# # Attention pipeline reschedule: score lookahead raised to four with exponent lookahead of three, new slot tables for projection and weighted-value jobs, and reordered per-slot work on SP, ACT, DVE and PE

A Trainium2 kernel in raw Bass, reviewed for correctness before it was run.

## The reference

~~~python
import numpy as np
import jax
import jax.numpy as jnp
def _softmax(x, axis=-1):
    return jax.nn.softmax(x, axis=axis)
def _gelu(x):
    return jax.nn.gelu(x, approximate=True)
def _silu(x):
    return jax.nn.silu(x)
def _sigmoid(x):
    return jax.nn.sigmoid(x)
def _layernorm(x, axis=-1, eps=1e-05):
    m = jnp.mean(x, axis=axis, keepdims=True)
    v = jnp.var(x, axis=axis, keepdims=True)
    return (x - m) / jnp.sqrt(v + eps)
def _scatter_add(tgt, idx, src, axis=0):
    return tgt.at[idx].add(src)
def _segment_sum(src, seg, n):
    return jax.ops.segment_sum(src, seg, n)
kernel_name = 'mk_prb_d1_jaxref_r8_d592c9'
def setup_inputs(seed: int=0):
    np.random.seed(seed)
    _w = jnp.asarray
    def _L0_attn_setup():
        import jax, jax.numpy as jnp
        import numpy as np
        EMB, HEADS, HIDDEN = (128, 16, 64)
        BS, N = (2, 256)
        key = jax.random.key(seed)
        ks = jax.random.split(key, 7)
        s_in = 1.0 / np.sqrt(EMB)
        s_u = 1.0 / np.sqrt(HEADS * HIDDEN)
        return {'x': jax.random.normal(ks[0], (BS, N, EMB), dtype=jnp.float32), 'w_q': jax.random.uniform(ks[1], (EMB, HEADS * HIDDEN), jnp.float32, -s_in, s_in), 'w_k': jax.random.uniform(ks[2], (EMB, HEADS * HIDDEN), jnp.float32, -s_in, s_in), 'w_v': jax.random.uniform(ks[3], (EMB, HEADS * HIDDEN), jnp.float32, -s_in, s_in), 'w_u': jax.random.uniform(ks[4], (HEADS * HIDDEN, EMB), jnp.float32, -s_u, s_u), 'b_u': jax.random.uniform(ks[5], (EMB,), jnp.float32, -s_u, s_u)}
    _L0_attn_in = _L0_attn_setup()
    def _L0_ffn_setup():
        import jax, jax.numpy as jnp
        import numpy as np
        B, S, H, F, E, K = (4, 512, 128, 512, 8, 2)
        LN_EPS = 1e-05
        key = jax.random.key(seed)
        kx, kr, k1, k2 = jax.random.split(key, 4)
        x = jax.random.normal(kx, (B, S, H), dtype=jnp.float32)
        gamma = jnp.ones((H,), jnp.float32)
        beta = jnp.zeros((H,), jnp.float32)
        Wr = jax.random.normal(kr, (H, E), jnp.float32) * 0.02
        br = jnp.zeros((E,), jnp.float32)
        W1 = jax.random.normal(k1, (E, H, F), jnp.float32) * (1.0 / np.sqrt(H))
        b1 = jnp.zeros((E, F), jnp.float32)
        W2 = jax.random.normal(k2, (E, F, H), jnp.float32) * (1.0 / np.sqrt(F))
        b2 = jnp.zeros((E, H), jnp.float32)
        return {'x': x, 'gamma': gamma, 'beta': beta, 'Wr': Wr, 'br': br, 'W1': W1, 'b1': b1, 'W2': W2, 'b2': b2}
    _L0_ffn_in = _L0_ffn_setup()
    _d = {'L0_attn_x': _L0_attn_in['x'], 'L0_attn_w_q': _L0_attn_in['w_q'], 'L0_attn_w_k': _L0_attn_in['w_k'], 'L0_attn_w_v': _L0_attn_in['w_v'], 'L0_attn_w_u': _L0_attn_in['w_u'], 'L0_attn_b_u': _L0_attn_in['b_u'], 'L0_ffn_gamma': _L0_ffn_in['gamma'], 'L0_ffn_beta': _L0_ffn_in['beta'], 'L0_ffn_Wr': _L0_ffn_in['Wr'], 'L0_ffn_br': _L0_ffn_in['br'], 'L0_ffn_W1': _L0_ffn_in['W1'], 'L0_ffn_b1': _L0_ffn_in['b1'], 'L0_ffn_W2': _L0_ffn_in['W2'], 'L0_ffn_b2': _L0_ffn_in['b2']}
    _x0 = _d['L0_attn_x']
    _d['L0_attn_x'] = jax.random.normal(jax.random.fold_in(jax.random.key(seed), 1), (4, 1024, 128), dtype=_x0.dtype)
    del _x0
    return _d
def reference(L0_attn_x, L0_attn_w_q, L0_attn_w_k, L0_attn_w_v, L0_attn_w_u, L0_attn_b_u, L0_ffn_gamma, L0_ffn_beta, L0_ffn_Wr, L0_ffn_br, L0_ffn_W1, L0_ffn_b1, L0_ffn_W2, L0_ffn_b2):
    def _L0_attn_ref(x, w_q, w_k, w_v, w_u, b_u):
        import jax, jax.numpy as jnp
        import numpy as np
        EMB, HEADS, HIDDEN = (128, 16, 64)
        BS, N = (2, 256)
        bs, n, emb = x.shape
        h, hd = (HEADS, HIDDEN)
        q = (x @ w_q).reshape(bs, n, h, hd)
        k = (x @ w_k).reshape(bs, n, h, hd)
        v = (x @ w_v).reshape(bs, n, h, hd)
        scale = 1.0 / jnp.sqrt(jnp.asarray(hd, dtype=x.dtype))
        q = q * scale
        k = k * scale
        dot = jnp.einsum('bqhd,bkhd->bhqk', q, k)
        causal = jnp.tril(jnp.ones((n, n), dtype=bool))
        dot = jnp.where(causal, dot, jnp.asarray(-jnp.inf, dtype=dot.dtype))
        att = jax.nn.softmax(dot, axis=-1)
        out = jnp.einsum('bhqk,bkhd->bqhd', att, v).reshape(bs, n, h * hd)
        return out @ w_u + b_u
    def _L0_ffn_ref(x, gamma, beta, Wr, br, W1, b1, W2, b2):
        import jax, jax.numpy as jnp
        import numpy as np
        B, S, H, F, E, K = (4, 512, 128, 512, 8, 2)
        LN_EPS = 1e-05
        residual = x
        mu = jnp.mean(x, axis=-1, keepdims=True)
        var = jnp.var(x, axis=-1, keepdims=True)
        xn = (x - mu) * jax.lax.rsqrt(var + LN_EPS) * gamma + beta
        probs = jax.nn.softmax(xn @ Wr + br, axis=-1)
        scores, idx = jax.lax.top_k(probs, K)
        def expert_fn(w):
            W1_e, b1_e, W2_e, b2_e = w
            return jax.nn.relu(xn @ W1_e + b1_e) @ W2_e + b2_e
        full = jax.lax.map(expert_fn, (W1, b1, W2, b2))
        full = jnp.moveaxis(full, 0, 2)
        c = jnp.einsum('ef,efh->eh', jax.nn.relu(b1), W2) + b2
        c_total = c.sum(axis=0)
        sel_full = jnp.take_along_axis(full, idx[..., None], axis=2)
        c_sel = c[idx]
        output = jnp.sum(scores[..., None] * (sel_full - c_sel + c_total), axis=2)
        return residual + output
    x = L0_attn_x
    xn = _layernorm(x, axis=-1)
    x = x + _L0_attn_ref(xn, L0_attn_w_q, L0_attn_w_k, L0_attn_w_v, L0_attn_w_u, L0_attn_b_u) + _L0_ffn_ref(xn, L0_ffn_gamma, L0_ffn_beta, L0_ffn_Wr, L0_ffn_br, L0_ffn_W1, L0_ffn_b1, L0_ffn_W2, L0_ffn_b2)
    return x
_drawn_inputs = setup_inputs
def setup_inputs(seed=0):
    import zlib
    import numpy as np
    out = dict(_drawn_inputs(seed))
    spreads = {'L0_ffn_gamma': (1.0, 0.6),
     'L0_ffn_beta': (0.0, 0.413),
     'L0_ffn_br': (0.0, 0.1),
     'L0_ffn_b1': (0.0, 0.269),
     'L0_ffn_b2': (0.0, 0.27)}
    factors = {'L0_attn_w_q': 8.0,
     'L0_attn_w_k': 8.0,
     'L0_attn_w_v': 4.174,
     'L0_attn_w_u': 4.242,
     'L0_attn_b_u': 5.634}
    for name, (base, spread) in spreads.items():
        noise = np.random.default_rng([zlib.crc32(name.encode()), seed]).standard_normal(out[name].shape)
        drawn = base * np.exp(spread * noise) if base else spread * noise
        out[name] = jnp.asarray(drawn.astype(out[name].dtype))
    for name, factor in factors.items():
        out[name] = (out[name] * factor).astype(out[name].dtype)
    return out
~~~

## The kernel before

This version passed the check below.

Parts that the change does not touch are left out, as marked.

~~~python
from contextlib import ExitStack
import concourse.bass as bass
from concourse import mybir
F32 = mybir.dt.float32
F32R = mybir.dt.float32r
BF16 = mybir.dt.bfloat16
ALU = mybir.AluOpType
ACT = mybir.ActivationFunctionType
AX = mybir.AxisListType
P = 128
LN_EPS = 1e-5
MASKED = -3.0e38
def build(nc, x, w_q, w_k, w_v, w_u, b_u, gamma, beta, w_r, b_r, w_1, b_1, w_2, b_2, out):
    NB, N, E = x.shape
    HD = 64
    H = w_q.shape[1] // HD
    NX, _, F = w_1.shape
    TOK = NB * N
    NT = TOK // P
    TB = N // P
    BLK = 512
    NG = TOK // BLK
    GB = N // BLK
    TG = BLK // P
    FB = F // P
    PAIRS = H // 2
    STEPS = NB * PAIRS
    SLOTS = 2 * TB
    QK_SCALE = 1.0 / HD
# ... lines 30 to 32 left out
    gate_dram = nc.dram_tensor("gate_rows", (NX * NT, P), F32).ap()
    gate_rows = gate_dram.rearrange("(e t) p -> e (t p)", e=NX)
    WQKV, WALL = 6, 10
    wsplit_dram = nc.dram_tensor("split_weights", (PAIRS, P, WALL * P), F32).ap()
    with ExitStack() as ctx:
        def sem(name):
            return ctx.enter_context(nc.semaphore(name))
        def sb(scope, name, shape, dt=F32):
            return scope.enter_context(nc.sbuf_tensor(name, shape, dt))
# ... lines 42 to 100 left out
        kl = [sb(att, f"kl{h}", [P, N], F32R) for h in range(2)]
        vv = sb(att, "vv", [P, TB, 2, P], F32R)
        prb = sb(att, "prb", [P, 4, N])
        pT_hi = [sb(att, f"pT_hi{g}", [P, TG * (g + 1), BLK], F32R) for g in range(GB)]
        pT_lo = [sb(att, f"pT_lo{g}", [P, TG * (g + 1), BLK], F32R) for g in range(GB)]
        o_1 = sb(att, "o_1", [P, 2, N], F32R)
        o_2 = sb(att, "o_2", [P, 2, N], F32R)
        nmax = sb(att, "nmax", [P, 4])
# ... lines 109 to 112 left out
        ps = ctx.enter_context(nc.psum_tensor("ps", [P, 8, BLK], F32))
# ... lines 114 to 120 left out
        rowsT, rowsT_sb, b1_relu, corr = sem("rowsT"), sem("rowsT_sb"), sem("b1_relu"), sem("corr")
        xT_ready, xT_hi, xT_lo = sem("xT_ready"), sem("xT_hi"), sem("xT_lo")
        x2_ready, x2_f, x2_hi, x2_lo = sem("x2_ready"), sem("x2_f"), sem("x2_hi"), sem("x2_lo")
        routed, shifted, exped, gated_up, gT_ready, gT_sb, gT_out = (
            sem("routed"), sem("shifted"), sem("exped"), sem("gated_up"), sem("gT_ready"), sem("gT_sb"), sem("gT_out"))
        w_split, w_saved = sem("w_split"), [sem(f"w_saved{k}") for k in range(5)]
        ld_e, w_hi_done, w_lo_done = sem("ld_e"), sem("w_hi_done"), sem("w_lo_done")
        h_ready, h_relu, h_hi, h_lo = sem("h_ready"), sem("h_relu"), sem("h_hi"), sem("h_lo")
        y_ready, y_gated, y_added = sem("y_ready"), sem("y_gated"), sem("y_added")
        ld_qkv, ld_out = sem("ld_qkv"), sem("ld_out")
        aux_ready, aux_hi, aux_free = sem("aux_ready"), sem("aux_hi"), sem("aux_free")
        qk_in = [sem("qk_in_a"), sem("qk_in_b")]
        s_ready, max_done, exp_done, rec_done, norm_done = (
            sem("s_ready"), sem("max_done"), sem("exp_done"), sem("rec_done"), sem("norm_done"))
        t_ready, t_hi, t_free = sem("t_ready"), sem("t_hi"), sem("t_free")
        o_ready, o_hi, o_lo, o_dup = sem("o_ready"), sem("o_hi"), sem("o_lo"), [sem(f"o_dup{g}") for g in range(GB)]
        zeroed = sem("zeroed")
        ld_res, f_ready, f_done, stored = sem("ld_res"), sem("f_ready"), sem("f_done"), sem("stored")
        ENGINES = 5
        MADE = 7
        def meet(eng, k):
            eng.drain().then_inc(phase, 1)
            eng.wait_ge(phase, ENGINES * k)
        def chunks(i):
            return [(j, min(TG, i + 1 - j)) for j in range(0, i + 1, TG)]
        HEAD_CHUNKS = sum(len(chunks(i)) for i in range(TB))
        CHUNKS = 2 * HEAD_CHUNKS
        def chunk_no(s):
            return HEAD_CHUNKS * (s // TB) + sum(len(chunks(i)) for i in range(s % TB))
        AUX0 = 6
        AUX_AT = {0: "Y0", 3: "Q0", 4: "VT0", 5: "VT1", 6: "Q1", 7: "Y1", 8: "K0", 9: "K1", 12: "V0", 14: "V1"}
        AUX = len(AUX_AT)
        AUX_NO = {job: k for k, job in enumerate(AUX_AT.values())}
        PV_AT = {1: (1, 1, 0, 3), 2: (1, 1, 3, 5), 3: (1, 1, 5, 8),
                 TB - 3: (0, 0, 0, 2), TB - 2: (0, 0, 2, 4),
                 TB + 1: (0, 1, 0, 3), TB + 2: (0, 1, 3, 5), TB + 3: (0, 1, 5, 8),
                 2 * TB - 3: (1, 0, 0, 2), 2 * TB - 2: (1, 0, 2, 4)}
        PV_NO = {(1, 1): 0, (0, 0): 1, (0, 1): 2, (1, 0): 3}
        PT_BANK, O_BANK, AUX_BANK = 4, 6, 7
        ZEROED = 7
        AHEAD = 3
        def score_view(m, i):
            b = 2 * (m % 2)
            if i < TG:
                return ps[:, b, 0:P * (i + 1)]
            return ps[:, b:b + 2, 0:P * (i + 1) // 2]
        def prob_view(m, i):
            v = prb[:, m % 4, 0:P * (i + 1)]
            return v if i < TG else v.rearrange("p (a n) -> p a n", a=2)
        block = ctx.enter_context(nc.Block())
        @block.sync
        def _(sp):
            for c in range(NB):
                sp.dma_start(xs[:, TB * c:TB * (c + 1), :], x_t[:, TB * c:TB * (c + 1), :]).then_inc(ld_x[c], 16)
            sp.wait_ge(made, 1)
            sp.dma_start(rows[0:b2_row, :], b_1.rearrange("e (f p) -> (e f) p", p=P)).then_inc(ld_rows, 16)
            sp.dma_start(rows[b2_row:gamma_row, :], b_2).then_inc(ld_rows, 16)
            sp.dma_start(rows[gamma_row:gamma_row + 1, :], gamma.rearrange("(a e) -> a e", a=1)).then_inc(ld_rows, 16)
            sp.dma_start(rows[beta_row:beta_row + 1, :], beta.rearrange("(a e) -> a e", a=1)).then_inc(ld_rows, 16)
            sp.dma_start(rows[bu_row:bu_row + 1, :], b_u.rearrange("(a e) -> a e", a=1)).then_inc(ld_rows, 16)
            for k, w in enumerate((w_q, w_k, w_v)):
                sp.dma_start(w_raw[:, k, :], w).then_inc(ld_raw, 16)
            for half in range(2):
                sp.dma_start(u_raw[HD * half:HD * (half + 1), :, :],
                             w_u.rearrange("(h d) e -> d h e", d=HD)).then_inc(ld_raw, 16)
            sp.dma_start(w2_all[:, :, :], w_2.rearrange("e (f p) n -> p (e f) n", p=P)).then_inc(ld_w2, 16)
            sp.dma_start(wr_sb[:, :], w_r).then_inc(ld_wr, 16)
            sp.dma_start(br_sb[:, :], b_r.rearrange("(a e) -> a e", a=1).to_broadcast([P, NX])).then_inc(ld_wr, 16)
            w_pairs = wsplit_dram.rearrange("g p (s n) -> p g s n", n=P)
            for k in range(3):
                sp.wait_ge(w_split, 2 * (k + 1))
# ... lines 192 to 223 left out
            def load_qkv(pair):
                sp.dma_start(w_qkv[:, :, :].bitcast(F32),
                             wsplit_dram[bass.ds(pair, 1), :, 0:WQKV * P].rearrange("a p (s n) -> (a p) s n", n=P)
                             ).then_inc(ld_qkv, 16)
            def load_out(pair):
                sp.dma_start(w_out[:, :, :].bitcast(F32),
                             wsplit_dram[bass.ds(pair, 1), :, WQKV * P:WALL * P].rearrange(
                                 "a p (s n) -> (a p) s n", n=P)).then_inc(ld_out, 16)
            def spread_qk(h):
                src = slice(HD * h, HD * (h + 1))
                for dst, st in ((qq[h][0:HD], q_st[src, 0]), (qq[h][HD:P], q_st[src, 1]),
                                (kh[h][0:HD], k_st[src, 0]), (kh[h][HD:P], k_st[src, 0]),
                                (kl[h][0:HD], k_st[src, 1]), (kl[h][HD:P], k_st[src, 1])):
                    sp.dma_start(dst.bitcast(F32), st.bitcast(F32)).then_inc(qk_in[h], 16)
            def dup_o(h, g, k):
                sp.wait_ge(o_hi, k)
                sp.dma_start(o_2[HD:P, h, BLK * g:BLK * (g + 1)].bitcast(F32),
                             o_1[0:HD, h, BLK * g:BLK * (g + 1)].bitcast(F32)).then_inc(o_dup[g], 16)
            load_qkv(0)
            load_out(0)
            sp.wait_ge(aux_free, 4)
            spread_qk(0)
            spread_qk(1)
            sp.wait_ge(aux_ready, AUX0)
            load_qkv(1)
            sp.wait_ge(zeroed, ZEROED)
            dup_o(1, 0, 1)
            with sp.Fori(0, STEPS) as it:
                this_pair, after_next = sp.snap(it % PAIRS), sp.snap((it + 2) % PAIRS)
                dup_o(1, 1, it * 4 + 2)
                dup_o(0, 0, it * 4 + 3)
                sp.wait_ge(aux_ready, it * AUX + AUX0 + AUX_NO["Y1"] + 1)
                load_out(this_pair)
                sp.wait_ge(aux_free, it * AUX + AUX0 + AUX_NO["K1"] + 1)
                sp.wait_ge(s_ready, it * SLOTS + TB)
                spread_qk(0)
                dup_o(0, 1, it * 4 + 4)
                sp.wait_ge(s_ready, it * SLOTS + 2 * TB)
                spread_qk(1)
                dup_o(1, 0, it * 4 + 5)
                sp.wait_ge(aux_ready, it * AUX + AUX0 + AUX_NO["V1"] + 1)
                load_qkv(after_next)
            dup_o(1, 1, STEPS * 4 + 2)
            sp.dma_start(res[:, :, :], x_t).then_inc(ld_res, 16)
            for g in range(NG):
                sp.wait_ge(f_done, g + 1)
                sp.dma_start(out_t[:, TG * g:TG * (g + 1), :], res[:, TG * g:TG * (g + 1), :]).then_inc(stored, 16)
            sp.wait_ge(stored, 16 * NG)
            sp.wait_ge(ld_qkv, 16 * (STEPS + 2))
            sp.wait_ge(ld_out, 16 * (STEPS + 1))
            for h in range(2):
                sp.wait_ge(qk_in[h], 96 * (STEPS + 1))
        @block.gpsimd
        def _(pool):
            nc.gpsimd.memset(rows[:, :], 0.0).then_inc(made, 1)
            nc.gpsimd.memset(ident[:, :], 0.0).then_inc(made, 1)
            nc.gpsimd.memset(ident_bf[:, :], 0.0).then_inc(made, 1)
            nc.gpsimd.memset(causal[:, :], 0.0).then_inc(made, 1)
            pool.wait_ge(made, 4)
            for m in (ident, ident_bf):
                nc.gpsimd.affine_select(out=m[:, :], in_=m[:, :], compare_op=ALU.not_equal, fill=1.0,
                                        base=0, pattern=[[-1, P]], channel_multiplier=1).then_inc(made, 1)
            nc.gpsimd.affine_select(out=causal[:, :], in_=causal[:, :], compare_op=ALU.is_ge, fill=MASKED,
                                    base=0, pattern=[[-1, P]], channel_multiplier=1).then_inc(made, 1)
            def scale_rows(t, norm):
                for c in range(NB):
                    v = t[:, TB * c:TB * (c + 1), :]
                    pool.wait_ge(rstd_done, norm * NB + c + 1)
                    r = stat[:, norm, 4, TB * c:TB * (c + 1)].unsqueeze(2).to_broadcast([P, TB, P])
                    nc.gpsimd.tensor_tensor(v, v, r, ALU.mult).then_inc(normed, 1)
            def split(k, dst, hi_src):
                src = w_raw[:, k, :].rearrange("p (g n) -> p g n", n=P)
                nc.gpsimd.tensor_scalar(dst[:, :, 0, :], src, 1.0, 1.0, ALU.mult, ALU.mult).then_inc(w_split, 1)
# ... lines 297 to 353 left out
            meet(pool, 2)
            for t in (o_1[:, :, :], o_2[:, :, :], vv[:, :, :, :], pT_hi[1][:, :, :]):
                nc.gpsimd.memset(t.bitcast(F32), 0.0).then_inc(zeroed, 1)
            for t in (pT_hi[0], pT_lo[0]):
# ... lines 358 to 364 left out
            normalise(1, 1)
            with pool.Fori(0, STEPS):
                for s in range(SLOTS):
                    normalise(s + 2, (s + 2) % TB)
        @block.scalar
        def _(act):
            def square(t, norm):
                for c in range(NB):
                    v = slice(TB * c, TB * (c + 1))
                    act.wait_ge(centred, norm * NB + c + 1)
                    nc.scalar.activation(sq[:, v, :], t[:, v, :], ACT.Square).then_inc(squared, 1)
            def deviation(norm):
                for c in range(NB):
                    v = slice(TB * c, TB * (c + 1))
                    act.wait_ge(sd_done, (2 * norm) * NB + 2 * c + 1)
                    nc.scalar.activation(stat[:, norm, 3, v], stat[:, norm, 2, v], ACT.Sqrt).then_inc(sd_done, 1)
            square(xs, 0)
            deviation(0)
            square(xs2, 1)
            act.wait_ge(rowsT_sb, 1)
            for g in range(NG):
                act.wait_ge(xT_ready, g + 1)
                s = slice(BLK * g, BLK * (g + 1))
                nc.scalar.activation(acc[:, s], ps[:, g % 2, :], ACT.Identity, bias=cols[:, bu_row:bu_row + 1]
                                     ).then_inc(xT_hi, 1)
                nc.scalar.activation(xnT_hi[:, s], ps[:, g % 2, :], ACT.Copy).then_inc(xT_hi, 1)
                if g == 1:
                    deviation(1)
            for g in range(NG):
                act.wait_ge(x2_ready, g + 1)
                nc.scalar.activation(x2T[:, BLK * g:BLK * (g + 1)], ps[:, 2 + g % 2, :], ACT.Identity,
                                     scale=cols[:, gamma_row:gamma_row + 1],
                                     bias=cols[:, beta_row:beta_row + 1]).then_inc(x2_f, 1)
            act.wait_ge(shifted, 1)
            nc.scalar.activation(prob[:, :, :], logit[:, :, :], ACT.Exp).then_inc(exped, 1)
            meet(act, 1)
            def relu(m, parity, loads, reads):
                act.wait_ge(ld_e, loads)
                for f in range(FB):
                    act.wait_ge(h_ready, m * FB + f + 1)
                    if reads is not None:
                        act.wait_ge(h_lo, reads + f + 1)
                    nc.scalar.activation(hid[:, f, :], ps[:, f, :], ACT.Relu, bias=par[parity][:, f:f + 1]
                                         ).then_inc(h_relu, 1)
            relu(0, 0, 64, None)
            with act.Fori(0, NX // 2) as it:
                for u in range(2 * NG):
                    relu(it * (2 * NG) + u + 1, (u + 1) // NG % 2, it * 128 + 64 * ((u + 1) // NG + 1),
                         it * (2 * NG * FB) + u * FB)
            meet(act, 2)
            def exponent(m, i, count):
                act.wait_ge(max_done, count)
                nc.scalar.activation(prob_view(m, i), score_view(m, i), ACT.Exp,
                                     bias=nmax[:, m % 4:m % 4 + 1],
                                     accum_out=rsum[:, m % 4:m % 4 + 1]).then_inc(exp_done, 1)
            def stage_hi(st, half, scale, ready):
                act.wait_ge(aux_ready, ready)
                nc.scalar.activation(st[:, 0, BLK * half:BLK * (half + 1)], ps[:, AUX_BANK, :], ACT.Copy,
                                     scale=scale).then_inc(aux_hi, 1)
            def stage_v(half, ready):
                act.wait_ge(aux_ready, ready)
                nc.scalar.activation(v_st[:, BLK * half:BLK * (half + 1)], ps[:, AUX_BANK, :], ACT.Copy
                                     ).then_inc(aux_free, 1)
            for k in range(4):
                stage_hi(q_st if k < 2 else k_st, k % 2, QK_SCALE if k < 2 else 1.0, k + 1)
            for k in range(2):
                stage_v(k, 5 + k)
            for m in range(AHEAD):
                exponent(m, m, m + 1)
            with act.Fori(0, STEPS) as it:
                for s in range(SLOTS):
                    i, il, g = s % TB, s % TG, s % TB // TG
                    for c, (j, nj) in enumerate(chunks(i)):
                        act.wait_ge(t_ready, it * CHUNKS + chunk_no(s) + c + 1)
                        nc.scalar.activation(
                            pT_hi[g][:, j:j + nj, P * il:P * (il + 1)],
                            ps[:, PT_BANK + (chunk_no(s) + c) % 2, 0:P * nj].rearrange("p (j q) -> p j q", q=P),
                            ACT.Copy).then_inc(t_hi, 1)
                    exponent(s + AHEAD, (s + AHEAD) % TB, it * SLOTS + s + AHEAD + 1)
                    job = AUX_AT.get(s)
                    ready = it * AUX + AUX0 + AUX_NO.get(job, 0) + 1
                    if job in ("Q0", "Q1", "K0", "K1"):
                        if job == "Q0":
                            for h in range(2):
                                act.wait_ge(qk_in[h], it * 96 + 96)
                        stage_hi(q_st if job[0] == "Q" else k_st, int(job[1]), QK_SCALE if job[0] == "Q" else 1.0,
                                 ready)
                    if job in ("VT0", "VT1"):
                        act.wait_ge(aux_ready, ready)
                        j = TG * int(job[2])
                        nc.scalar.activation(
                            vv[:, j:j + TG, :, 0:HD],
                            ps[:, AUX_BANK, :].rearrange("p (j h d) -> p j h d", h=2, d=HD),
                            ACT.Copy).then_inc(aux_hi, 1)
                    if job in ("V0", "V1"):
                        stage_v(int(job[1]), ready)
                    if s in PV_AT:
                        h, g, _, end = PV_AT[s]
                        if end == TG * (g + 1):
                            act.wait_ge(o_ready, it * 4 + PV_NO[h, g] + 1)
                            nc.scalar.activation(o_1[:, h, BLK * g:BLK * (g + 1)], ps[:, O_BANK, :], ACT.Copy
                                                 ).then_inc(o_hi, 1)
            act.wait_ge(o_ready, STEPS * 4 + 1)
            nc.scalar.activation(o_1[:, 1, BLK:N], ps[:, O_BANK, :], ACT.Copy).then_inc(o_hi, 1)
        @block.vector
        def _(dve):
            steps = [0]
            def step(ins):
                steps[0] += 1
                ins.then_inc(dve_step, 1)
                dve.wait_ge(dve_step, steps[0])
            def centre(src, dst, norm):
                for c in range(NB):
                    v = slice(TB * c, TB * (c + 1))
                    if norm == 0:
                        dve.wait_ge(ld_x[c], 16)
                    else:
                        dve.wait_ge(normed, c + 1)
                    step(nc.vector.tensor_reduce(stat[:, norm, 0, v], src[:, v, :], AX.X, ALU.add))
                    step(nc.vector.tensor_scalar(stat[:, norm, 1, v], stat[:, norm, 0, v], 1.0 / E, None, ALU.mult))
                    nc.vector.tensor_tensor(dst[:, v, :], src[:, v, :],
                                            stat[:, norm, 1, v].unsqueeze(2).to_broadcast([P, TB, P]),
                                            ALU.subtract).then_inc(centred, 1)
            def variance(norm):
                for c in range(NB):
                    v = slice(TB * c, TB * (c + 1))
                    dve.wait_ge(squared, norm * NB + c + 1)
                    step(nc.vector.tensor_reduce(stat[:, norm, 0, v], sq[:, v, :], AX.X, ALU.add))
                    nc.vector.tensor_scalar(stat[:, norm, 2, v], stat[:, norm, 0, v], 1.0 / E, LN_EPS,
                                            ALU.mult, ALU.add).then_inc(sd_done, 1)
                    dve.wait_ge(sd_done, (2 * norm) * NB + 2 * c + 2)
                    nc.vector.reciprocal(stat[:, norm, 4, v], stat[:, norm, 3, v]).then_inc(rstd_done, 1)
# ... lines 497 to 578 left out
            meet(dve, 2)
            def row_max(m, i, count):
                dve.wait_ge(s_ready, count)
                nc.vector.tensor_reduce(nmax[:, m % 4:m % 4 + 1], score_view(m, i), AX.X if i < TG else AX.XY,
                                        ALU.max, negate=True).then_inc(max_done, 1)
            def row_recip(m, count):
                dve.wait_ge(exp_done, count)
                nc.vector.reciprocal(rinv[:, m % 4:m % 4 + 1], rsum[:, m % 4:m % 4 + 1]).then_inc(rec_done, 1)
            def stage_lo(st, half, scale, his):
                dve.wait_ge(aux_hi, his)
                s = slice(BLK * half, BLK * (half + 1))
                nc.vector.scalar_tensor_tensor(out=st[:, 1, s], in0=ps[:, AUX_BANK, :], scalar=scale,
                                               in1=st[:, 0, s].bitcast(F32), op0=ALU.mult, op1=ALU.subtract
                                               ).then_inc(aux_free, 1)
            def add_out(half, block, ready):
                dve.wait_ge(aux_ready, ready)
                v = acc[:, bass.ts(block, BLK)]
                nc.vector.tensor_tensor(v, ps[:, AUX_BANK, :], v, ALU.add).then_inc(aux_free, 1)
            def out_lo(h, g, his):
                dve.wait_ge(o_hi, his)
                q = slice(BLK * g, BLK * (g + 1))
                nc.vector.tensor_tensor(o_2[0:HD, h, q], ps[0:HD, O_BANK, :], o_1[0:HD, h, q].bitcast(F32),
                                        ALU.subtract).then_inc(o_lo, 1)
            HIS0, HIS = 4, 6
            his_no = {job: k for k, job in enumerate(j for j in AUX_AT.values() if j[0] in "QK" or j[:2] == "VT")}
            for k in range(4):
                stage_lo(q_st if k < 2 else k_st, k % 2, QK_SCALE if k < 2 else 1.0, k + 1)
            nc.vector.memset(pT_lo[1][:, :, :].bitcast(F32), 0.0).then_inc(zeroed, 1)
            for m in range(AHEAD):
                row_max(m, m, m + 1)
            row_recip(0, 1)
            row_recip(1, 2)
            for k, free in enumerate((t_free, t_free, o_hi, o_lo)):
                nc.vector.memset(spare[:, 3 + k:4 + k], 0.0).then_inc(free, 1)
            with dve.Fori(0, STEPS) as it:
                for s in range(SLOTS):
                    i, il, g = s % TB, s % TG, s % TB // TG
                    row_max(s + AHEAD, (s + AHEAD) % TB, it * SLOTS + s + AHEAD + 1)
                    row_recip(s + 2, it * SLOTS + s + 3)
                    for c, (j, nj) in enumerate(chunks(i)):
                        dve.wait_ge(t_hi, it * CHUNKS + chunk_no(s) + c + 1)
                        d = (slice(None), slice(j, j + nj), slice(P * il, P * (il + 1)))
                        nc.vector.tensor_tensor(
                            pT_lo[g][d],
                            ps[:, PT_BANK + (chunk_no(s) + c) % 2, 0:P * nj].rearrange("p (j q) -> p j q", q=P),
                            pT_hi[g][d].bitcast(F32), ALU.subtract).then_inc(t_free, 1)
                    job = AUX_AT.get(s)
                    his = it * HIS + HIS0 + his_no.get(job, 0) + 1
                    if job in ("Q0", "Q1", "K0", "K1"):
                        stage_lo(q_st if job[0] == "Q" else k_st, int(job[1]), QK_SCALE if job[0] == "Q" else 1.0, his)
                    if job in ("VT0", "VT1"):
                        dve.wait_ge(aux_hi, his)
                        j = TG * int(job[2])
                        nc.vector.tensor_tensor(
                            vv[:, j:j + TG, :, HD:P],
                            ps[:, AUX_BANK, :].rearrange("p (j h d) -> p j h d", h=2, d=HD),
                            vv[:, j:j + TG, :, 0:HD].bitcast(F32), ALU.subtract).then_inc(aux_free, 1)
                    if job in ("Y0", "Y1"):
                        half = int(job[1])
                        add_out(half, (it + STEPS - 1) % STEPS // PAIRS * GB + half, it * AUX + AUX0 + AUX_NO[job] + 1)
                    if s in PV_AT:
                        h, g, _, end = PV_AT[s]
                        if end == TG * (g + 1):
                            out_lo(h, g, it * 4 + PV_NO[h, g] + 2)
            out_lo(1, 1, STEPS * 4 + 2)
            for half in range(GB):
                add_out(half, (NB - 1) * GB + half, STEPS * AUX + AUX0 + half + 1)
            dve.wait_ge(ld_res, 16)
            for g in range(NG):
                dve.wait_ge(f_ready, g + 1)
                v = res[:, TG * g:TG * (g + 1), :]
                nc.vector.tensor_tensor(v, ps[:, g % 2, :].rearrange("p (t e) -> p t e", e=P), v, ALU.add
                                        ).then_inc(f_done, 1)
        @block.tensor
        def _(pe):
            pe.wait_ge(made, MADE)
            pe.wait_ge(ld_rows, 5 * 16)
            pe.transpose(ps[:, 5, 0:P], rows[:, :], ident[:, :]).then_inc(rowsT, 1)
            for g in range(NG):
                pe.wait_ge(normed, g // 2 + 1)
                if g >= 2:
                    pe.wait_ge(xT_lo, g - 1)
                for t in range(TG):
                    mm = pe.transpose(ps[:, g % 2, P * t:P * (t + 1)], xs[:, TG * g + t, :], ident[:, :])
                mm.then_inc(xT_ready, 1)
            pe.wait_ge(b1_relu, 1)
            pe.wait_ge(ld_w2, 16)
            for e in range(NX):
                for f in range(FB):
                    mm = pe.matmul(ps[:, 6, e:e + 1], w2_all[:, e * FB + f, :], relu_b1[:, e * FB + f:e * FB + f + 1],
                                   start=(f == 0), stop=(f == FB - 1))
            mm.then_inc(corr, 1)
            for g in range(NG):
                pe.wait_ge(normed, NB + g // 2 + 1)
# ... lines 673 to 718 left out
            def project(slot, block):
                s = bass.ts(block, BLK)
                three(aux, w_qkv[:, 2 * slot, :], w_qkv[:, 2 * slot + 1, :], xnT_hi[:, s], xnT_lo[:, s],
                      True, True).then_inc(aux_ready, 1)
            def scores(m, i, h):
                b, n = 2 * (m % 2), P * (i + 1)
                qt = qq[h][:, P * i:P * (i + 1)]
                halves = [(b, 0, max(n, 2 * P))] if i < TG else [(b, 0, n // 2), (b + 1, n // 2, n // 2)]
                for bank, k0, nk in halves:
                    last = bank == halves[-1][0]
                    pe.matmul(ps[:, bank, 0:nk], qt, kh[h][:, k0:k0 + nk], start=True, stop=False)
                    pe.matmul(ps[:, bank, 0:nk], qt, kl[h][:, k0:k0 + nk], start=False, stop=not last)
                    if last:
                        d = n - k0
                        pe.matmul(ps[:, bank, d - P:d], ident_bf[:, :], causal[:, :], start=False, stop=True
                                  ).then_inc(s_ready, 1)
            def transposes(m, bank, j, nj):
                for k in range(nj):
                    mm = pe.transpose(ps[:, bank, P * k:P * (k + 1)], prb[:, m % 4, P * (j + k):P * (j + k + 1)],
                                      ident[:, :])
                mm.then_inc(t_ready, 1)
            def weighted(h, g, first, end):
                for j in range(first, end):
                    q0 = P * min(max(j - TG * g, 0), TG - 2)
                    last = j == TG * (g + 1) - 1
                    for part, p in enumerate((pT_hi[g], pT_lo[g])):
                        mm = pe.matmul(ps[:, O_BANK, q0:BLK], vv[:, j, h, :], p[:, j, q0:BLK],
                                       start=(j == 0 and part == 0), stop=(last and part == 1))
                if last:
                    mm.then_inc(o_ready, 1)
            def project_out(half):
                q = slice(BLK * half, BLK * (half + 1))
                for h in range(2):
                    pe.matmul(aux, w_out[:, 2 * h, :], o_1[:, h, q], start=(h == 0), stop=False)
                    mm = pe.matmul(aux, w_out[:, 2 * h + 1, :], o_2[:, h, q], start=False, stop=(h == 1))
                mm.then_inc(aux_ready, 1)
            pe.wait_ge(ld_qkv, 16)
            for k in range(AUX0):
                pe.wait_ge(aux_free, k)
                project(k // 2, k % 2)
            pe.wait_ge(qk_in[0], 96)
            for m in range(AHEAD):
                if m == 2:
                    pe.wait_ge(exp_done, 1)
                scores(m, m, 0)
            pe.wait_ge(zeroed, ZEROED)
            with pe.Fori(0, STEPS) as it:
                next_b = (it + 1) % STEPS // PAIRS * GB
                for s in range(SLOTS):
                    m = s + AHEAD
                    if m % TB == 0:
                        pe.wait_ge(qk_in[m // TB % 2], it * 96 + 96 * (1 + m // SLOTS))
                    pe.wait_ge(exp_done, it * SLOTS + m - 1)
                    scores(m, m % TB, m // TB % 2)
                    if s in PV_AT:
                        h, g, first, end = PV_AT[s]
                        if first == 0:
                            pe.wait_ge(o_lo, it * 4 + PV_NO[h, g] + 1)
                            done = chunk_no(TB * h + TG * (g + 1)) - (CHUNKS if s < TG else 0)
                            pe.wait_ge(t_free, it * CHUNKS + done + 2)
                        if (h, g, first) == (0, 0, 0):
                            pe.wait_ge(aux_free, it * AUX + AUX0 + AUX_NO["VT0"] + 1)
                        weighted(h, g, first, end)
                    pe.wait_ge(norm_done, it * SLOTS + s + 1)
                    for c, (j, nj) in enumerate(chunks(s % TB)):
                        no = chunk_no(s) + c
                        pe.wait_ge(t_free, it * CHUNKS + no + 1)
                        transposes(s, PT_BANK + no % 2, j, nj)
                    job = AUX_AT.get(s)
                    if job:
                        pe.wait_ge(aux_free, it * AUX + AUX0 + AUX_NO[job])
                    if job in ("Q0", "Q1", "K0", "K1", "V0", "V1"):
                        if job == "Q0":
                            pe.wait_ge(ld_qkv, it * 16 + 32)
                        project("QKV".index(job[0]), next_b + int(job[1]))
                    if job in ("VT0", "VT1"):
                        for k in range(TG):
                            j = TG * int(job[2]) + k
                            mm = pe.transpose(ps[:, AUX_BANK, P * k:P * (k + 1)], v_st[:, P * j:P * (j + 1)],
                                              ident[:, :])
                        mm.then_inc(aux_ready, 1)
                    if job == "Y0":
                        pe.wait_ge(ld_out, it * 16 + 16)
                        pe.wait_ge(o_dup[0], it * 32 + 16)
                        pe.wait_ge(o_lo, it * 4 + 1)
                        project_out(0)
                    if job == "Y1":
                        pe.wait_ge(o_dup[1], it * 32 + 16)
                        pe.wait_ge(o_lo, it * 4 + 2)
                        project_out(1)
            pe.wait_ge(o_lo, STEPS * 4 + 1)
            pe.wait_ge(t_free, STEPS * CHUNKS + 2)
            weighted(1, 1, 0, TB)
            pe.wait_ge(ld_out, STEPS * 16 + 16)
            for g in range(GB):
                pe.wait_ge(o_dup[g], STEPS * 32 + 16)
            pe.wait_ge(o_lo, STEPS * 4 + 2)
            for half in range(GB):
                pe.wait_ge(aux_free, STEPS * AUX + AUX0 + half)
                project_out(half)
            pe.wait_ge(exp_done, STEPS * SLOTS + AHEAD)
            pe.wait_ge(aux_free, STEPS * AUX + AUX0 + GB)
            for g in range(NG):
                if g >= 2:
                    pe.wait_ge(f_done, g - 1)
                for t in range(TG):
                    mm = pe.transpose(ps[:, g % 2, P * t:P * (t + 1)], acc[:, BLK * g + P * t:BLK * g + P * (t + 1)],
                                      ident[:, :])
                mm.then_inc(f_ready, 1)
_INS = ["L0_attn_x", "L0_attn_w_q", "L0_attn_w_k", "L0_attn_w_v", "L0_attn_w_u", "L0_attn_b_u",
        "L0_ffn_gamma", "L0_ffn_beta", "L0_ffn_Wr", "L0_ffn_br", "L0_ffn_W1", "L0_ffn_b1",
        "L0_ffn_W2", "L0_ffn_b2"]
def kernel(**inputs):
    import numpy as np
    import concourse.bacc as bacc
    from concourse.bass_utils import run_bass_kernel_spmd
    nc = bacc.Bacc("TRN2", target_bir_lowering=False, num_devices=1)
    arrays, args = {}, []
    for name in _INS:
        a = np.ascontiguousarray(inputs[name])
        arrays[f"in_{name}"] = a
        args.append(nc.dram_tensor(f"in_{name}", a.shape, mybir.dt.from_np(a.dtype), kind="ExternalInput").ap())
    shape = arrays["in_L0_attn_x"].shape
    args.append(nc.dram_tensor("out_0", shape, F32, kind="ExternalOutput").ap())
    build(nc, *args)
    r = run_bass_kernel_spmd(nc, [arrays], core_ids=[0])
    return r.results[0]["out_0"]
~~~

## The change

The change deepens the attention pipeline so that scores and row maxima run four tiles ahead while exponentials stay three ahead. Each slot now does its latency-bound work first (transposes, hi/lo splits, projection jobs) and issues the next scores and weighted-value matmuls afterwards, which gives the tensor engine independent work while other engines catch up. The Q, K and V projection jobs and the weighted-value jobs move to earlier slots. Evacuation of the weighted output moves one slot after its last matmul, through `EVAC_AT`, and the sync engine's DMA order follows the new slots.

~~~diff
--- before.py
+++ after.py
@@ -147,19 +147,21 @@
         CHUNKS = 2 * HEAD_CHUNKS
         def chunk_no(s):
             return HEAD_CHUNKS * (s // TB) + sum(len(chunks(i)) for i in range(s % TB))
         AUX0 = 6
-        AUX_AT = {0: "Y0", 3: "Q0", 4: "VT0", 5: "VT1", 6: "Q1", 7: "Y1", 8: "K0", 9: "K1", 12: "V0", 14: "V1"}
+        AUX_AT = {0: "Q0", 1: "Y0", 2: "Q1", 3: "VT0", 4: "K0", 5: "K1", 6: "VT1", 7: "Y1", 10: "V0", 12: "V1"}
         AUX = len(AUX_AT)
         AUX_NO = {job: k for k, job in enumerate(AUX_AT.values())}
-        PV_AT = {1: (1, 1, 0, 3), 2: (1, 1, 3, 5), 3: (1, 1, 5, 8),
-                 TB - 3: (0, 0, 0, 2), TB - 2: (0, 0, 2, 4),
-                 TB + 1: (0, 1, 0, 3), TB + 2: (0, 1, 3, 5), TB + 3: (0, 1, 5, 8),
-                 2 * TB - 3: (1, 0, 0, 2), 2 * TB - 2: (1, 0, 2, 4)}
+        PV_AT = {0: (1, 1, 0, 3), 1: (1, 1, 3, 5), 2: (1, 1, 5, 8),
+                 TG: (0, 0, 0, 2), TG + 1: (0, 0, 2, 4),
+                 TB: (0, 1, 0, 3), TB + 1: (0, 1, 3, 5), TB + 2: (0, 1, 5, 8),
+                 TB + TG: (1, 0, 0, 2), TB + TG + 1: (1, 0, 2, 4)}
+        EVAC_AT = {s + 1: (h, g) for s, (h, g, _, end) in PV_AT.items() if end == TG * (g + 1)}
         PV_NO = {(1, 1): 0, (0, 0): 1, (0, 1): 2, (1, 0): 3}
         PT_BANK, O_BANK, AUX_BANK = 4, 6, 7
         ZEROED = 7
-        AHEAD = 3
+        AHEAD = 4
+        EXP_AHEAD = 3
         def score_view(m, i):
             b = 2 * (m % 2)
             if i < TG:
                 return ps[:, b, 0:P * (i + 1)]
@@ -250,20 +252,20 @@
             dup_o(1, 0, 1)
             with sp.Fori(0, STEPS) as it:
                 this_pair, after_next = sp.snap(it % PAIRS), sp.snap((it + 2) % PAIRS)
                 dup_o(1, 1, it * 4 + 2)
+                sp.wait_ge(aux_free, it * AUX + AUX0 + AUX_NO["K1"] + 1)
+                sp.wait_ge(s_ready, it * SLOTS + TB)
+                spread_qk(0)
                 dup_o(0, 0, it * 4 + 3)
                 sp.wait_ge(aux_ready, it * AUX + AUX0 + AUX_NO["Y1"] + 1)
                 load_out(this_pair)
-                sp.wait_ge(aux_free, it * AUX + AUX0 + AUX_NO["K1"] + 1)
-                sp.wait_ge(s_ready, it * SLOTS + TB)
-                spread_qk(0)
-                dup_o(0, 1, it * 4 + 4)
                 sp.wait_ge(s_ready, it * SLOTS + 2 * TB)
                 spread_qk(1)
-                dup_o(1, 0, it * 4 + 5)
+                dup_o(0, 1, it * 4 + 4)
                 sp.wait_ge(aux_ready, it * AUX + AUX0 + AUX_NO["V1"] + 1)
                 load_qkv(after_next)
+                dup_o(1, 0, it * 4 + 5)
             dup_o(1, 1, STEPS * 4 + 2)
             sp.dma_start(res[:, :, :], x_t).then_inc(ld_res, 16)
             for g in range(NG):
                 sp.wait_ge(f_done, g + 1)
@@ -428,9 +430,9 @@
             for k in range(4):
                 stage_hi(q_st if k < 2 else k_st, k % 2, QK_SCALE if k < 2 else 1.0, k + 1)
             for k in range(2):
                 stage_v(k, 5 + k)
-            for m in range(AHEAD):
+            for m in range(EXP_AHEAD):
                 exponent(m, m, m + 1)
             with act.Fori(0, STEPS) as it:
                 for s in range(SLOTS):
                     i, il, g = s % TB, s % TG, s % TB // TG
@@ -439,9 +441,8 @@
                         nc.scalar.activation(
                             pT_hi[g][:, j:j + nj, P * il:P * (il + 1)],
                             ps[:, PT_BANK + (chunk_no(s) + c) % 2, 0:P * nj].rearrange("p (j q) -> p j q", q=P),
                             ACT.Copy).then_inc(t_hi, 1)
-                    exponent(s + AHEAD, (s + AHEAD) % TB, it * SLOTS + s + AHEAD + 1)
                     job = AUX_AT.get(s)
                     ready = it * AUX + AUX0 + AUX_NO.get(job, 0) + 1
                     if job in ("Q0", "Q1", "K0", "K1"):
                         if job == "Q0":
@@ -457,14 +458,14 @@
                             ps[:, AUX_BANK, :].rearrange("p (j h d) -> p j h d", h=2, d=HD),
                             ACT.Copy).then_inc(aux_hi, 1)
                     if job in ("V0", "V1"):
                         stage_v(int(job[1]), ready)
-                    if s in PV_AT:
-                        h, g, _, end = PV_AT[s]
-                        if end == TG * (g + 1):
-                            act.wait_ge(o_ready, it * 4 + PV_NO[h, g] + 1)
-                            nc.scalar.activation(o_1[:, h, BLK * g:BLK * (g + 1)], ps[:, O_BANK, :], ACT.Copy
-                                                 ).then_inc(o_hi, 1)
+                    if s in EVAC_AT:
+                        h, g = EVAC_AT[s]
+                        act.wait_ge(o_ready, it * 4 + PV_NO[h, g] + 1)
+                        nc.scalar.activation(o_1[:, h, BLK * g:BLK * (g + 1)], ps[:, O_BANK, :], ACT.Copy
+                                             ).then_inc(o_hi, 1)
+                    exponent(s + EXP_AHEAD, (s + EXP_AHEAD) % TB, it * SLOTS + s + EXP_AHEAD + 1)
             act.wait_ge(o_ready, STEPS * 4 + 1)
             nc.scalar.activation(o_1[:, 1, BLK:N], ps[:, O_BANK, :], ACT.Copy).then_inc(o_hi, 1)
         @block.vector
         def _(dve):
@@ -612,9 +613,8 @@
                 nc.vector.memset(spare[:, 3 + k:4 + k], 0.0).then_inc(free, 1)
             with dve.Fori(0, STEPS) as it:
                 for s in range(SLOTS):
                     i, il, g = s % TB, s % TG, s % TB // TG
-                    row_max(s + AHEAD, (s + AHEAD) % TB, it * SLOTS + s + AHEAD + 1)
                     row_recip(s + 2, it * SLOTS + s + 3)
                     for c, (j, nj) in enumerate(chunks(i)):
                         dve.wait_ge(t_hi, it * CHUNKS + chunk_no(s) + c + 1)
                         d = (slice(None), slice(j, j + nj), slice(P * il, P * (il + 1)))
@@ -635,12 +635,12 @@
                             vv[:, j:j + TG, :, 0:HD].bitcast(F32), ALU.subtract).then_inc(aux_free, 1)
                     if job in ("Y0", "Y1"):
                         half = int(job[1])
                         add_out(half, (it + STEPS - 1) % STEPS // PAIRS * GB + half, it * AUX + AUX0 + AUX_NO[job] + 1)
-                    if s in PV_AT:
-                        h, g, _, end = PV_AT[s]
-                        if end == TG * (g + 1):
-                            out_lo(h, g, it * 4 + PV_NO[h, g] + 2)
+                    if s in EVAC_AT:
+                        h, g = EVAC_AT[s]
+                        out_lo(h, g, it * 4 + PV_NO[h, g] + 2)
+                    row_max(s + AHEAD, (s + AHEAD) % TB, it * SLOTS + s + AHEAD + 1)
             out_lo(1, 1, STEPS * 4 + 2)
             for half in range(GB):
                 add_out(half, (NB - 1) * GB + half, STEPS * AUX + AUX0 + half + 1)
             dve.wait_ge(ld_res, 16)
@@ -757,29 +757,15 @@
                 pe.wait_ge(aux_free, k)
                 project(k // 2, k % 2)
             pe.wait_ge(qk_in[0], 96)
             for m in range(AHEAD):
-                if m == 2:
-                    pe.wait_ge(exp_done, 1)
+                if m >= 2:
+                    pe.wait_ge(exp_done, m - 1)
                 scores(m, m, 0)
             pe.wait_ge(zeroed, ZEROED)
             with pe.Fori(0, STEPS) as it:
                 next_b = (it + 1) % STEPS // PAIRS * GB
                 for s in range(SLOTS):
-                    m = s + AHEAD
-                    if m % TB == 0:
-                        pe.wait_ge(qk_in[m // TB % 2], it * 96 + 96 * (1 + m // SLOTS))
-                    pe.wait_ge(exp_done, it * SLOTS + m - 1)
-                    scores(m, m % TB, m // TB % 2)
-                    if s in PV_AT:
-                        h, g, first, end = PV_AT[s]
-                        if first == 0:
-                            pe.wait_ge(o_lo, it * 4 + PV_NO[h, g] + 1)
-                            done = chunk_no(TB * h + TG * (g + 1)) - (CHUNKS if s < TG else 0)
-                            pe.wait_ge(t_free, it * CHUNKS + done + 2)
-                        if (h, g, first) == (0, 0, 0):
-                            pe.wait_ge(aux_free, it * AUX + AUX0 + AUX_NO["VT0"] + 1)
-                        weighted(h, g, first, end)
                     pe.wait_ge(norm_done, it * SLOTS + s + 1)
                     for c, (j, nj) in enumerate(chunks(s % TB)):
                         no = chunk_no(s) + c
                         pe.wait_ge(t_free, it * CHUNKS + no + 1)
@@ -805,8 +791,22 @@
                     if job == "Y1":
                         pe.wait_ge(o_dup[1], it * 32 + 16)
                         pe.wait_ge(o_lo, it * 4 + 2)
                         project_out(1)
+                    m = s + AHEAD
+                    if m % TB == 0:
+                        pe.wait_ge(qk_in[m // TB % 2], it * 96 + 96 * (1 + m // SLOTS))
+                    pe.wait_ge(exp_done, it * SLOTS + m - 1)
+                    scores(m, m % TB, m // TB % 2)
+                    if s in PV_AT:
+                        h, g, first, end = PV_AT[s]
+                        if first == 0:
+                            pe.wait_ge(o_lo, it * 4 + PV_NO[h, g] + 1)
+                            done = chunk_no(TB * h + TG * (g + 1)) - (CHUNKS if s < TG else 0)
+                            pe.wait_ge(t_free, it * CHUNKS + done + 2)
+                        if (h, g, first) == (0, 0, 0):
+                            pe.wait_ge(aux_free, it * AUX + AUX0 + AUX_NO["VT0"] + 1)
+                        weighted(h, g, first, end)
             pe.wait_ge(o_lo, STEPS * 4 + 1)
             pe.wait_ge(t_free, STEPS * CHUNKS + 2)
             weighted(1, 1, 0, TB)
             pe.wait_ge(ld_out, STEPS * 16 + 16)
@@ -815,9 +815,9 @@
             pe.wait_ge(o_lo, STEPS * 4 + 2)
             for half in range(GB):
                 pe.wait_ge(aux_free, STEPS * AUX + AUX0 + half)
                 project_out(half)
-            pe.wait_ge(exp_done, STEPS * SLOTS + AHEAD)
+            pe.wait_ge(exp_done, STEPS * SLOTS + EXP_AHEAD)
             pe.wait_ge(aux_free, STEPS * AUX + AUX0 + GB)
             for g in range(NG):
                 if g >= 2:
                     pe.wait_ge(f_done, g - 1)
~~~

## The check

The check is the build for the chip, then a run in the instruction-level simulator with its race detector on. The run must end, and the outputs must be finite and agree with the reference within bounds. The ways it can end:

A. it passes
B. a data race: two accesses to the same memory (SBUF, PSUM or DRAM) that nothing orders, a PSUM bank conflict among them
C. a semaphore race: a wait that different increments can meet, or an increment or clear that is not ordered with a wait and can change what the wait sees
D. deadlock or hang: instructions wait on each other for ever, whether the build finds the cycle, the simulator stops, or the run times out
E. NaN or inf turns up in an output or on the way
F. wrong values: finite, but they differ from the reference by more than the check allows
G. a read of memory that was never written or still holds another tile's data, or an access out of bounds
H. the build refuses the kernel: no space, an operand or instruction that the hardware rules do not allow, or a check of the builder such as low-precision accumulation
I. the chip stops the program with an error

## The review, before the run

Constants: TB=8, SLOTS=16, STEPS=32, CHUNKS=24, AUX=10. Slot n is counted over all steps.

**Score banks 0–3.** `scores(s+4)` waits `exp_done >= it*SLOTS+m-1`, so exponent m-2, the last reader of that bank pair, is done. `row_max(m-2)` precedes that exponent through `max_done`. The prologue waits 1 and 2 for m=2 and 3. Exponent n+2 ends ACT slot n-1, so the wait points backwards.

**prb, rsum, nmax, rinv (four slots).**
- `exponent(s+3)` reuses the prb slot of tile s-1. ACT has already waited `t_ready` for that tile.
- rsum of tile s-1 was read in DVE slot s-3, before the `max_done` that the exponent waits on.
- `row_max(s+4)` overwrites nmax of tile s. Its `s_ready` implies exponents through s+2.
- `row_recip(s+2)` follows `t_hi` of slot s-1, hence normalise(s-1). Its guarantee is unchanged.

**pT buffers.** pT[0] is written in slots 0–3 and 8–11 and read in 4–5 and 12–13. pT[1] is written in 4–7 and 12–15 and read in 8–10 and in 0–2 of the next step. Each rewrite waits for a transpose that PE issues after the last read. The `t_free` thresholds come to +6, +14, +18 and +2, each covering exactly the needed chunks. The `s < TG` correction applies only to slot 0.

**vv.** VT0 (slot 3) and VT1 (slot 6) follow the old (1,1) reads in slots 0–2. The (0,0) product waits for VT0. The (0,1) product in slot 8 needs VT1, which has no explicit wait there. Y1 in slot 7 waits `aux_free` at +7 past AUX0, which is VT1 freed.

**O bank.** `EVAC_AT` is {3:(1,1), 6:(0,0), 11:(0,1), 14:(1,0)}. The next groups start in slots 4, 8, 12 and 0, each after an `o_lo` wait that matches `PV_NO`. `o_hi` ends at 1+128+1=130, which equals the tail wait `STEPS*4+2`.

**AUX bank.** `AUX_NO` and `his_no` are derived from the new table, so PE, ACT and DVE count in the same order. Every job waits for the previous one's `aux_free`.

**q_st/k_st and spreads.** Q0 is now in slot 0. ACT still waits for both `qk_in` at it*96+96, which is the previous step's spreads. `spread_qk(0)` needs K1 (slot 5) and `s_ready` +8 (slot 3), and its result is first used in slot 12. `spread_qk(1)` needs `s_ready` +16 (slot 11), and its result is used in slot 4 of the next step. Batches on one semaphore do not overlap, and each wait asks for the full total.

**o_1, o_2 and duplicates.** Y0 waits `o_dup[0]` at it*32+16, which is the initial copy plus two per step. No further copy of group 0 can start before slot 6. Y1 in slot 7 waits `o_dup[1]` at it*32+16. The next copy on it needs the slot 11 evacuation. Rewrites of o_1 follow these PE waits.

**Weights.** `load_out` follows Y1's `aux_ready`. `load_qkv` follows V1's. Y0 and Q0 wait for the matching totals.

**Deadlock.** SP's first wait in a step is the slot 3 evacuation, and PE needs nothing new from SP before Y1 in slot 7. Slot 12 needs only the spread issued after slot 5. Q0 needs loads issued after slot 12 of the previous step. DVE's final `row_max(s+4)` needs PE slot s, whose `exp_done` wait needs only ACT slot s-1. No cycle was found.

**Tail.** There are 516 score tiles and 515 exponents. PE waits 515, which frees banks 0–1 (tile 514). The extra tile 515 lies in bank 2, and the final transposes use only banks 0–1. Only `row_max` reads it.

**Numerics and legality.** Operand shapes, dtypes and start flags are the same. Only order moves.

**Least trust.** The SP reorder around `dup_o` and `spread_qk`, together with the (0,1) product's indirect cover through Y1. Both close on the counts above. The omitted bodies (normalise, allocation of `res`) are unchanged, and the only new unordered tail work is `row_max(515)`.

Chances: A 86%, B 5%, C 2%, D 4%, E 0.5%, F 1.5%, G 0.5%, H 0.5%, I 0%.

Forecast: A.

## The result

The version passed the check.

## Which parts matter

Each of these was run through the same check:

- the change without its part at lines 254 to 266 (from `dup_o(0, 0, it * 4 + 3)`) of the kernel before: passed the check
- the change without its part at lines 461 to 616 (from `if s in PV_AT:`) of the kernel before: failed with a data race ("RaceCondition: Single-core race (core 0) / WRITE(nmax) without proper synchronization with prior op WRITE(nmax) which is DVE instruction #543, but this WRITE is only synchronized with DVE instructions through #539. / Prior Instruction I-2308 : DVE TensorReduce wait:S[s_ready]>=R[DVE_tmp_2305] out=[dt.float32@nmax_set:[[4, 128], [1, 1]]] in=[dt.float32@ps_set:[[4096, 128], [512, 2], [1, 320]]] op=AluOpType.max axis=AxisListType.XY negate=True  update:S[max_done]++1")
- the change without its part at lines 768 to 819 (from `m = s + AHEAD`) of the kernel before: deadlocked ("DeadlockException: Deadlock detected! / simulate(): machine quiescent with 13 timeline(s) still parked — deadlock: /   core 0 I-261: parked on SemWait { wait: SyncWait { sync_type: semaphore, id: 173, ant_name: Some("f_done"), wait_mode: sem_ge_imm, wait_value: Some(1), wait_reg: None }, receive_overhead_ns: 0 }")

## Why

Five chains that the pass rests on are retraced here. The failing runs bear directly on two of them.

**nmax and the score banks.** `row_max(s + AHEAD, ...)` at the end of DVE slot s rewrites the `nmax` column of tile s, because columns go by `m % 4`.
- Its `s_ready` comes from `scores`, which PE issues after `pe.wait_ge(exp_done, it * SLOTS + m - 1)`. With m = s+4 that means exponents through tile s+2 are done.
- Each of those exponents waited on `max_done`. So the old write and the old read of that column are both behind the new write. The same wait frees the score bank pair.

The run without the part at lines 461 to 616 shows two writes with no such chain between them.
- There DVE kept `row_max` at the top of the slot and also had the new one at the end. The loop had no `exponent`, since its old line was gone and its new one left out.
- The reported prior write reads 2 × 320 = 640 columns, so i = 4, which is slot 0 or 8. The prologue gives 3 exponents and PE slot 1 needs 4, so only slot 0 of the first trip is reachable.
- Both calls wait for the same `s_ready` value, which orders nothing between them. The report is a race on `nmax`.
- PE would also have starved at slot 1; the race was reported first.

**The tail count.** `exp_done` reaches 3 + 32 × 16 = 515, and `pe.wait_ge(exp_done, STEPS * SLOTS + EXP_AHEAD)` asks for 515. Tile 515 has no exponent, but it lies in bank 2, and the final transposes use `g % 2`, banks 0 and 1.

The run without the part at lines 768 to 819 kept `+ AHEAD`, which is 516.
- In code order, SP's `f_done` wait follows its loop and its last `dup_o`. DVE's `f_done` increment follows its `f_ready` wait. PE's `f_ready` transposes follow the `exp_done` wait. ACT's last exponent is inside its loop.
- So SP waits for DVE, DVE for PE, and PE for a 516th exponent that no code issues.
- The printed line shows a wait for `f_done` at 1. Its low number, I-261, fits SP, whose block is written first. PE's own position is not printed; it follows from the counts.
- No race was reported before this stop, so that run does not show that the old PE order inside the loop is wrong.

**vv.** The (1,1) reads end in slot 2, and PE issues VT0's transposes in slot 3, so ACT cannot rewrite `vv` early. The (0,1) product first reads a VT1 block (j = 4) in slot 9. Y1's wait in slot 7 asks for `aux_free` at +7, which is VT1's release. Moving VT0 to slot 1 would let ACT overwrite j = 3 while that slot's `weighted` still reads it (not run). Moving Y1 past slot 9 would leave no `aux_free` wait for VT1 before that read. PE's `o_lo` and `t_free` waits in slot 8 are on later DVE work, and whether they would cover it was not run.

**O bank.** Evacuations fall in slots 3, 6, 11 and 14. The next groups start in slots 4, 8, 12 and 0, each behind `pe.wait_ge(o_lo, it * 4 + PV_NO[h, g] + 1)`. Evacuations and `PV_NO` keep one order, so `o_hi`, `o_lo` and `o_ready` advance in the same order, the first two starting one ahead.

**Staging and DMA.** Q0 in slot 0 rewrites `q_st` only after ACT's `qk_in` waits at `it * 96 + 96`, which cover the previous spreads. The run without the SP part passed, so the new SP order is not needed to pass this check.

**Not settled.** The first failing run mixed old and new halves of one move. The second kept the old PE order whole, and the old tail wait, which the new `AHEAD` made 516, against 515 exponents. They test the coupling of the parts, not each slot choice. No timing is shown, so the gain in speed is open.

## On a chip

Nothing shown ran on a chip. The Trainium skill's page "PSUM — Partial Sum Buffer" says two engines on one bank and quadrant at once end in an error status and often wrong data, so the semaphore ordering of the score, transpose, O and AUX banks must also hold under real engine timing. The simulator pass supports that ordering but does not measure it.

## The review in hindsight

The forecast was right. Two steps decided it, and the runs later touched both.

The first was the chain from `exp_done` through `s_ready` to `row_max`: "Its `s_ready` implies exponents through s+2." The run with doubled `row_max` calls had no such round trip between its two writes for one tile.

The second was the tail count: "There are 516 score tiles and 515 exponents. PE waits 515". That is the number the other failing run got wrong by keeping `+ AHEAD`, which is 516.

One choice is open to question, and one slot was named wrongly. The review gave least trust to "the SP reorder around `dup_o` and `spread_qk`", and the run without that reorder passed, which shows that the reorder is not needed, not that it was free of risk. The two lookahead constants, which must agree across ACT, DVE, PE and the tail, deserved a place there too.

It also said the (0,1) product "in slot 8 needs VT1". `PV_AT` gives slot 8 the blocks 0 to 2, and the first VT1 block, j = 4, is read in slot 9. The cover it named, Y1's `aux_free` wait, still holds.

## What to carry to other kernels

When one lookahead constant is split into two, recount every prologue, loop wait and tail wait that used the old name; here a tail wait one above the number of exponents issued hung the program at its end. Where one engine writes the same small buffer repeatedly, find the wait that orders the writes; here it is a round trip through other engines. Two writes by one engine that wait for the same semaphore value were reported as a race. Moving an instruction means checking both its removal and its insertion, since half a move gives either a duplicate or a missing producer.
